# Block transposes of the quantised FFN weights moved from the PE and PSUM to crossbar DMA transposes on the SP queue

A Trainium2 kernel in raw Bass, reviewed for correctness before it was run.

## The reference

~~~python
import numpy as np
import jax
import jax.numpy as jnp
def _softmax(x, axis=-1):
    return jax.nn.softmax(x, axis=axis)
def _gelu(x):
    return jax.nn.gelu(x, approximate=True)
def _silu(x):
    return jax.nn.silu(x)
def _sigmoid(x):
    return jax.nn.sigmoid(x)
def _layernorm(x, axis=-1, eps=1e-05):
    m = jnp.mean(x, axis=axis, keepdims=True)
    v = jnp.var(x, axis=axis, keepdims=True)
    return (x - m) / jnp.sqrt(v + eps)
def _scatter_add(tgt, idx, src, axis=0):
    return tgt.at[idx].add(src)
def _segment_sum(src, seg, n):
    return jax.ops.segment_sum(src, seg, n)
kernel_name = 'mk_prb_d1_jaxref_r4_5f0852'
def setup_inputs(seed: int=0):
    np.random.seed(seed)
    _w = jnp.asarray
    def _L0_attn_setup():
        import jax, jax.numpy as jnp
        import numpy as np
        HIDDEN = 1024
        NUM_HEADS = 32
        HEAD_DIM = HIDDEN // NUM_HEADS
        THRESH = 0.001
        key = jax.random.key(seed)
        ks = jax.random.split(key, 9)
        w_std = 0.02
        x = jax.random.normal(ks[0], (4, 1024, HIDDEN), dtype=jnp.float32)
        Wq = jax.random.normal(ks[1], (HIDDEN, HIDDEN), dtype=jnp.float32) * w_std
        bq = jax.random.normal(ks[2], (HIDDEN,), dtype=jnp.float32) * w_std
        Wk = jax.random.normal(ks[3], (HIDDEN, HIDDEN), dtype=jnp.float32) * w_std
        bk = jax.random.normal(ks[4], (HIDDEN,), dtype=jnp.float32) * w_std
        Wv = jax.random.normal(ks[5], (HIDDEN, HIDDEN), dtype=jnp.float32) * w_std
        bv = jax.random.normal(ks[6], (HIDDEN,), dtype=jnp.float32) * w_std
        Wo = jax.random.normal(ks[7], (HIDDEN, HIDDEN), dtype=jnp.float32) * w_std
        bo = jax.random.normal(ks[8], (HIDDEN,), dtype=jnp.float32) * w_std
        return {'x': x, 'Wq': Wq, 'bq': bq, 'Wk': Wk, 'bk': bk, 'Wv': Wv, 'bv': bv, 'Wo': Wo, 'bo': bo}
    _L0_attn_in = _L0_attn_setup()
    def _L0_ffn_setup():
        import jax, jax.numpy as jnp
        import numpy as np
        H = 1024
        I = 3584
        G = 128
        def dequant(q, s, g=G):
            O, In = q.shape
            return (q.reshape(O, In // g, g).astype(s.dtype) * s[:, :, None]).reshape(O, In)
        key = jax.random.key(seed)
        ks = jax.random.split(key, 7)
        x = jax.random.normal(ks[0], (2, 512, H), dtype=jnp.float32)
        def mk_qlinear(kq, ksc, out_d, in_d):
            q = jax.random.randint(kq, (out_d, in_d), -8, 8, dtype=jnp.int32)
            s = jax.random.uniform(ksc, (out_d, in_d // G), dtype=jnp.float32, minval=0.005, maxval=0.02)
            return (q, s)
        gate_q, gate_s = mk_qlinear(ks[1], ks[2], I, H)
        up_q, up_s = mk_qlinear(ks[3], ks[4], I, H)
        down_q, down_s = mk_qlinear(ks[5], ks[6], H, I)
        return {'x': x, 'gate_q': gate_q, 'gate_s': gate_s, 'up_q': up_q, 'up_s': up_s, 'down_q': down_q, 'down_s': down_s}
    _L0_ffn_in = _L0_ffn_setup()
    _d = {'L0_attn_x': _L0_attn_in['x'], 'L0_attn_Wq': _L0_attn_in['Wq'], 'L0_attn_bq': _L0_attn_in['bq'], 'L0_attn_Wk': _L0_attn_in['Wk'], 'L0_attn_bk': _L0_attn_in['bk'], 'L0_attn_Wv': _L0_attn_in['Wv'], 'L0_attn_bv': _L0_attn_in['bv'], 'L0_attn_Wo': _L0_attn_in['Wo'], 'L0_attn_bo': _L0_attn_in['bo'], 'L0_ffn_gate_q': _L0_ffn_in['gate_q'], 'L0_ffn_gate_s': _L0_ffn_in['gate_s'], 'L0_ffn_up_q': _L0_ffn_in['up_q'], 'L0_ffn_up_s': _L0_ffn_in['up_s'], 'L0_ffn_down_q': _L0_ffn_in['down_q'], 'L0_ffn_down_s': _L0_ffn_in['down_s']}
    _x0 = _d['L0_attn_x']
    _d['L0_attn_x'] = jax.random.normal(jax.random.fold_in(jax.random.key(seed), 1), (4, 512, 1024), dtype=_x0.dtype)
    del _x0
    return _d
def reference(L0_attn_x, L0_attn_Wq, L0_attn_bq, L0_attn_Wk, L0_attn_bk, L0_attn_Wv, L0_attn_bv, L0_attn_Wo, L0_attn_bo, L0_ffn_gate_q, L0_ffn_gate_s, L0_ffn_up_q, L0_ffn_up_s, L0_ffn_down_q, L0_ffn_down_s):
    def _L0_attn_ref(x, Wq, bq, Wk, bk, Wv, bv, Wo, bo):
        import jax, jax.numpy as jnp
        import numpy as np
        HIDDEN = 1024
        NUM_HEADS = 32
        HEAD_DIM = HIDDEN // NUM_HEADS
        THRESH = 0.001
        B, S, Hd = x.shape
        H, D = (NUM_HEADS, HEAD_DIM)
        q = (x @ Wq.T + bq).reshape(B, S, H, D)
        k = (x @ Wk.T + bk).reshape(B, S, H, D)
        v = (x @ Wv.T + bv).reshape(B, S, H, D)
        inv_sqrt_d = np.float32(1.0 / np.sqrt(D))
        scores = jnp.einsum('bshd,bsgd->bshg', q, k) * inv_sqrt_d
        scores = jnp.where(scores > THRESH, scores, -jnp.inf)
        attn = jax.nn.softmax(scores, axis=-1)
        out = jnp.einsum('bshg,bsgd->bshd', attn, v).reshape(B, S, Hd)
        return out @ Wo.T + bo
    def _L0_ffn_ref(x, gate_q, gate_s, up_q, up_s, down_q, down_s):
        import jax, jax.numpy as jnp
        import numpy as np
        H = 1024
        I = 3584
        G = 128
        def dequant(q, s, g=G):
            O, In = q.shape
            return (q.reshape(O, In // g, g).astype(s.dtype) * s[:, :, None]).reshape(O, In)
        Wg = dequant(gate_q, gate_s)
        Wu = dequant(up_q, up_s)
        Wd = dequant(down_q, down_s)
        gate_score = jax.nn.silu(jnp.einsum('bsh,ih->bsi', x, Wg))
        intermediate = gate_score * jnp.einsum('bsh,ih->bsi', x, Wu)
        return jnp.einsum('bsi,hi->bsh', intermediate, Wd)
    x = L0_attn_x
    xn = _layernorm(x, axis=-1)
    x = x + _L0_attn_ref(xn, L0_attn_Wq, L0_attn_bq, L0_attn_Wk, L0_attn_bk, L0_attn_Wv, L0_attn_bv, L0_attn_Wo, L0_attn_bo) + _L0_ffn_ref(xn, L0_ffn_gate_q, L0_ffn_gate_s, L0_ffn_up_q, L0_ffn_up_s, L0_ffn_down_q, L0_ffn_down_s)
    return x
_drawn_inputs = setup_inputs
def setup_inputs(seed=0):
    import zlib
    import numpy as np
    out = dict(_drawn_inputs(seed))
    spreads = {}
    factors = {'L0_attn_Wq': 6.413,
     'L0_attn_bq': 8.0,
     'L0_attn_Wk': 6.279,
     'L0_attn_bk': 8.0,
     'L0_attn_Wv': 4.759,
     'L0_attn_bv': 8.0,
     'L0_attn_Wo': 4.758,
     'L0_attn_bo': 38.11}
    for name, (base, spread) in spreads.items():
        noise = np.random.default_rng([zlib.crc32(name.encode()), seed]).standard_normal(out[name].shape)
        drawn = base * np.exp(spread * noise) if base else spread * noise
        out[name] = jnp.asarray(drawn.astype(out[name].dtype))
    for name, factor in factors.items():
        out[name] = (out[name] * factor).astype(out[name].dtype)
    return out
~~~

## The kernel before

This version passed the check below.

Parts that the change does not touch are left out, as marked.

~~~python
from contextlib import ExitStack
import numpy as np
import concourse.bass as bass
from concourse import mybir
F32 = mybir.dt.float32
F16 = mybir.dt.float16
I32 = mybir.dt.int32
ALU = mybir.AluOpType
ACT = mybir.ActivationFunctionType
AX_X = mybir.AxisListType.X
P = 128
HI, LO = 0, 1
BANK = 512
def build(nc, x_in, Wq, bq, Wk, bk, Wv, bv, Wo, bo, gate_q, gate_s, up_q, up_s, down_q, down_s, out):
    B, S, H = x_in.shape
    T = B * S
    KT = H // P
    DH = 32
    NH = H // DH
    TG = P // DH
    GROUPS = P // TG
    INTER = gate_q.shape[0]
    NI = INTER // P
    TT = T // P
    HALF = T // 2
    CHUNK = T // 4
    CT = CHUNK // P
    EPS = 1e-5
    THRESH = 0.001
    INV_SQRT_D = float(np.float32(1.0 / np.sqrt(DH)))
    W_SCALE = 64.0
    W_UNSCALE = 1.0 / W_SCALE
# ... lines 33 to 35 left out
    ctx_dram = nc.dram_tensor("ctx_scratch", [TT, P, 2, KT, P], F16).ap()
    xt_dram = nc.dram_tensor("xt_scratch", [TT, P, 2, KT, P], F16).ap()
    with ExitStack() as whole:
        def sem(name):
            return whole.enter_context(nc.semaphore(name))
        def sb(stack, name, shape, dt):
            return stack.enter_context(nc.sbuf_tensor(name, shape, dt))
# ... lines 43 to 45 left out
        psum = whole.enter_context(nc.psum_tensor("banks", [P, 8, BANK], F32))
# ... lines 47 to 66 left out
        LOWER = 74 * 1024
# ... lines 68 to 129 left out
        pv_done = sem("pv_done")
        pv_out = [sem("pv_out_act"), sem("pv_out_dve")]
        ctx_hi = sem("ctx_hi")
        ctx_lo = sem("ctx_lo")
        ctx_stored = sem("ctx_stored")
        scales_loaded = sem("scales_loaded")
        xt_loaded = sem("xt_loaded")
        wo_loaded = [sem(f"wo_loaded{k}") for k in range(2)]
        wo_turned = sem("wo_turned")
        wo_hi = sem("wo_hi")
        wo_lo = sem("wo_lo")
        ctx_loaded = [sem(f"ctx_loaded{k}") for k in range(2)]
        proj_done = sem("proj_done")
        proj_out = sem("proj_out")
        q_loaded = [sem(f"q_loaded{k}") for k in range(3)]
        q_conv = [sem(f"q_conv{k}") for k in range(3)]
        q_turned = [sem(f"q_turned{k}") for k in range(3)]
        q_ready = [sem(f"q_ready{k}") for k in range(3)]
        gu_done = sem("gu_done")
        gu_first = sem("gu_first")
        gu_added = sem("gu_added")
        silu_done = sem("silu_done")
        h_done = sem("h_done")
        h_hi = sem("h_hi")
        h_lo = sem("h_lo")
        down_done = sem("down_done")
        down_copied = sem("down_copied")
        down_added = sem("down_added")
        tail_done = sem("tail_done")
        tail_added = sem("tail_added")
        res_loaded = [sem(f"res_loaded{k}") for k in range(4)]
        y_stored = sem("y_stored")
        anchors = sem("anchors")
        def anchor(eng):
            eng.sem_inc(anchors, 1)
        block = whole.enter_context(nc.Block())
        GATE, UP, DOWN = 0, 1, 2
        Q, K, V = 0, 1, 2
        STEPS = [["T0"], ["T1"], ["T2"], ["T3"], ["T4"], ["T5"], ["T6", "T7"], ["S0"], ["S1"], ["S2"],
                 ["S3"], ["T8"], ["T9"], ["T10"], ["T11"], ["X"], [], [], [], ["T12"], ["T13", "V0"],
                 ["T14", "V1"], ["T15", "V2"], ["V3"]]
        QUARTERS = len(STEPS)
        STATS_AT, ROOT_AT, NORM_AT, SHIFT_AT, EXP_AT, MASK_AT, DIVIDE_AT, P_AT = 6, 8, 9, 10, 11, 12, 13, 15
        CONTEXT_AT = 2
        LAST_UNITS = (QUARTERS - 2) // 2
        def walk(eng, first, body):
            first()
            body(1)
            with eng.Fori(2, TT - 1) as i:
                body(i)
            body(TT - 1)
            body(TT)
        NEXT_NORM = 18
        def opening(weights, first_x, quarter, next_norm, next_x):
# ... lines 184 to 194 left out
        def steps_of(i, s):
            for name in STEPS[s]:
                kind, n = name[0], int(name[1:] or 0)
                if kind == "X":
                    if not isinstance(i, int) or i + 1 < TT:
                        yield kind, n
                else:
# ... lines 202 to 214 left out
        BATCH_BANK = 2
        def pair(n):
            return psum[:, 4 + 2 * n:6 + 2 * n, :].rearrange("p b c -> p (b c)")
        X_TURN = 4
# ... lines 219 to 250 left out
        def batch_dest(eng, j, m):
# ... lines 252 to 255 left out
            if m >= 12:
                return probs_t[:, (m - 12) * 8 * P:(m - 11) * 8 * P]
            return turned[:, m // 4, :].rearrange("p (t x) -> p t x", x=NH)[:, :, 8 * (m % 4):8 * (m % 4) + 8]
        def batch_source(m):
            return batch_bank(m) if m >= 12 else batch_bank(m).rearrange("p (x t) -> p t x", t=P)
        FIRST_DOWN = 20
        EARLY = 16 - FIRST_DOWN // 2
        def downs(t, idx):
            if idx % 2:
                return
            if idx >= FIRST_DOWN and has_prev(t):
                yield 1, (idx - FIRST_DOWN) // 2
            if idx < FIRST_DOWN and not (isinstance(t, int) and t < 2):
                yield 2, EARLY + idx // 2
        def downs_before(t, idx):
            if idx > FIRST_DOWN:
                return 16 * (t - 1) + (idx - FIRST_DOWN + 1) // 2
            if isinstance(t, int) and t < 2:
                return 0
            return 16 * (t - 2) + (EARLY + (idx + 1) // 2)
        def adds_to(idx):
            return idx - 2 * (1 + idx // 16)
        def has_prev(t):
            return not (isinstance(t, int) and t == 0)
        def has_next(t):
            return not (isinstance(t, int) and t == NI - 1)
        OUT = -1
        LEAD = 11
        TAIL = [(NI - 2, d) for d in range(EARLY, 16)] + [(NI - 1, d) for d in range(LEAD)]
        for d in range(LEAD, 16):
            TAIL += [(OUT, d - LEAD), (NI - 1, d)]
        TAIL += [(OUT, u) for u in range(16 - LEAD, TT)]
        def by_pool(item):
            return item[1] % 3 == (1 if item[0] == OUT else 0)
        TAIL_FROM = 16 * (NI - 2) + EARLY
        TAIL_POOL = [item for item in TAIL if by_pool(item)]
        TAIL_FAST = [item for item in TAIL if not by_pool(item)]
        def made_by(items, half):
            return 1 + max(n for n, (t, d) in enumerate(items) if t == NI - 1 and d // 8 == half)
        TURN_UP, TURN_DOWN, TURN_GATE = 5, 11, 25
        AFTER_TURN = {(TURN_UP + 1) // 2 + EARLY, (TURN_DOWN + 1) // 2 + EARLY, (TURN_GATE + 1 - FIRST_DOWN) // 2}
        def halves_of(d):
            return (1, 0) if d in AFTER_TURN else (0, 1)
        CONV_DOWN, CONV_GATE, CONV_UP = 7, 21, 27
        LAST_USE = (30, 31, 29)
        def gu_pair(n):
            return psum[:, 2 * n:2 * n + 2, :].rearrange("p b c -> p (b c)")
        def turned_weights(mat, t):
            if mat == DOWN:
                return down_t[:, :, :, :].rearrange("p a k o -> p (a k o)")[:, bass.ds((t % 2) * KT * P, KT * P)]
            return gu_t[:, mat, :, :].rearrange("p k o -> p (k o)")
        h_flat = h_parts.rearrange("p a b c d -> p (a b c d)")
        def h_part(t, half, part):
            return h_flat[:, bass.ds((t % 2) * (4 * HALF) + (half * 2 + part) * HALF, HALF)]
        def tiles(eng, body):
            body(0)
            body(1)
            with eng.Fori(2, NI - 1) as t:
                body(t)
            body(NI - 1)
        @block.tensor
        def _(pe):
            mm, turn = nc.tensor.matmul, nc.tensor.transpose
            pe.wait_ge(const_ready, 2)
            def weights(w):
# ... lines 321 to 328 left out
                for k in range(KT):
                    last = turn(weight_pair(w)[:, k * P:(k + 1) * P], w_rows[:, w % 4, k * P:(k + 1) * P],
                                ident32[:])
                last.then_inc(w_turned, 1)
            def turn_x(i):
                pe.wait_ge(xn_ready, i + 1)
                if isinstance(i, int) and i == 0:
                    pe.wait_ge(w_hi, X_TURN - 2)
                    pe.wait_ge(w_lo, X_TURN - 2)
                elif isinstance(i, int) and i == 1:
                    pe.wait_ge(w_hi, 3 * KT - 2)
                    pe.wait_ge(w_lo, 3 * KT - 2)
                else:
                    pe.wait_ge(s_out, (i - 2) * 4 + 3)
                for k in range(KT):
                    last = turn(x_pair(i)[:, k * P:(k + 1) * P], x_tile[:, k * P:(k + 1) * P], ident32[:])
                last.then_inc(x_turned, 1)
            def project(i, s):
# ... lines 347 to 371 left out
            def scores(j, k):
                if k == 0:
                    pe.wait_ge(batch_out[0], j * 8 + 4)
                    pe.wait_ge(batch_out[1], j * 8 + 4)
                    wait_pos(pe, pv_out[0], j * 4)
                    wait_pos(pe, pv_out[1], j * 4)
                elif k >= 2:
                    pe.wait_ge(s_out, j * 4 + (k - 1))
# ... lines 380 to 384 left out
            def head_products(j, k):
# ... lines 386 to 389 left out
                elif k == 1:
# ... lines 391 to 393 left out
                    else:
                        pe.wait_ge(x_lo, min(j + 3, TT))
                        pe.wait_ge(x_hi, min(j + 3, TT))
                else:
                    pe.wait_ge(pv_out[0], j * 4 + (k - 1))
                    pe.wait_ge(pv_out[1], j * 4 + (k - 1))
                pe.wait_ge(batch_out[k % 2], j * 8 + (6 + k // 2 + 1))
                for n in range(8):
# ... lines 402 to 409 left out
            def turn_wo(n2):
                n, half = n2 // 2, n2 % 2
                pe.wait_ge(wo_loaded[n % 2], 16 * (n // 2 + 1))
                if n2 == 0:
                    pe.wait_ge(unit_copied, TT * 6)
                else:
                    pe.wait_ge(wo_hi, n2)
                    pe.wait_ge(wo_lo, n2)
                for k in range(4):
                    last = turn(psum[:, 1, k * P:(k + 1) * P],
                                wo_rows[:, n % 2, (4 * half + k) * P:(4 * half + k + 1) * P], ident32[:])
                last.then_inc(wo_turned, 1)
            def output_unit(n, ks):
# ... lines 423 to 431 left out
                for k in ks:
                    for m, (wp, cp) in enumerate(((HI, HI), (HI, LO), (LO, HI))):
                        last = mm(psum[:, output_bank(n), :], wo_t[:, wp, k, ho * P:(ho + 1) * P],
                                  ctx_t[c % 2][:, :, cp, k, :], start=(k == 0 and m == 0),
                                  stop=(k == KT - 1 and m == 2))
                if ks[-1] == KT - 1:
                    last.then_inc(proj_done, 1)
            def tile_2(i):
                for s in range(QUARTERS):
# ... lines 441 to 443 left out
                        if s < 2 * KT:
                            turn_wo(s)
                        if s >= 2:
                            output_unit(s // 2 - 1, range(4 * (s % 2), 4 * (s % 2) + 4))
                    for kind, n in steps_of(i, s):
                        if kind == "X":
                            turn_x(i + 1)
                        elif kind == "T":
                            batch(i - 1, n)
                        elif kind == "S":
                            scores(i - 1, n)
                        else:
                            head_products(i - 1, n)
            walk(pe, lambda: opening(weights, lambda: turn_x(0), first_quarter, lambda: None,
                             lambda: turn_x(1)), tile_2)
            def turn_q(mat, t, downs_made):
                pe.wait_ge(q_conv[mat], t + 1)
                wait_pos(pe, down_copied, 2 * downs_made - 1)
                bank = psum[:, 6, :].bitcast(F16)
                for k in range(KT):
                    last = turn(bank[:, k * P:(k + 1) * P], q_16[:, mat, k * P:(k + 1) * P], ident16[:])
                last.then_inc(q_turned[mat], 1)
            for n in range(LAST_UNITS, 4 * KT):
                if n == 4 * KT - 1:
                    pe.wait_ge(pv_out[0], TT * 4)
                    pe.wait_ge(pv_out[1], TT * 4)
                    turn_q(GATE, 0, 0)
                    pe.wait_ge(q_ready[GATE], 1)
                    turn_q(UP, 0, 0)
                output_unit(n, range(KT))
            def gate_up(t, idx):
                mat, g, half = idx // 16, idx // 2 % 8, idx % 2
                if idx in (0, 16):
                    pe.wait_ge(q_ready[mat], t + 1)
                if idx >= 3 or has_prev(t):
                    tile_of, before = (t, idx - 3) if idx >= 3 else (t - 1, LAST_USE[idx])
                    if before // 2 % 8:
                        pe.wait_ge(gu_added, tile_of * 28 + (adds_to(before) + 1))
                    else:
                        pe.wait_ge(gu_first, tile_of * 4 + (2 * (before // 16) + before % 2 + 1))
                for c in range(2):
                    for part in (HI, LO):
                        last = mm(psum[:, 2 * (idx % 3) + c, :], gu_t[:, mat, g, :],
                                  xt[:, (2 * half + c) * CT:(2 * half + c + 1) * CT, part, g, :],
                                  start=(part == HI), stop=(part == LO))
                last.then_inc(gu_done, 1)
            def down_operands(t, d):
                if d == 0:
                    pe.wait_ge(q_ready[DOWN], t + 1)
                if d % 8 == 0:
                    pe.wait_ge(h_lo, t * 2 + (d // 8 + 1))
            def down_half(bank, t, d, c):
                half, ho = d // 8, d % 8
                weights = down_t[:, :, :, :].rearrange("p a k o -> p (a k o)")
                for part in (HI, LO):
                    at = (t % 2) * (4 * HALF) + ((half * 2 + part) * HALF + c * BANK)
                    last = mm(psum[:, bank, :], weights[:, bass.ds((t % 2) * (KT * P) + ho * P, P)],
                              h_flat[:, bass.ds(at, BANK)], start=(part == HI), stop=(part == LO))
                return last
            def down(t, d, n, order, order_before, turned=None):
                down_operands(t, d)
                for c in order:
                    wait_pos(pe, down_copied, 2 * n + (order_before.index(c) - 1))
                    if c == 0 and turned:
                        pe.wait_ge(q_ready[turned[0]], turned[1])
                    down_half(6 + c, t, d, c).then_inc(down_done, 1)
            pe.wait_ge(proj_out, 4 * KT)
            pe.wait_ge(xt_loaded, 4 * 16)
            def tile(t):
                for idx in range(32):
                    gate_up(t, idx)
                    for back, d in downs(t, idx):
                        turned = {TURN_UP + 1: (UP, t + 1), TURN_DOWN + 1: (DOWN, t)}.get(idx)
                        if idx == TURN_GATE + 1 and has_next(t):
                            turned = (GATE, t + 2)
                        down(t - back, d, 16 * (t - back) + d, halves_of(d), halves_of((d - 1) % 16), turned)
                    if idx == TURN_UP and has_prev(t):
                        turn_q(UP, t, downs_before(t, idx))
                    if idx == TURN_DOWN and has_prev(t):
                        if isinstance(t, int) and t == 1:
                            pe.wait_ge(q_ready[UP], t + 1)
                        turn_q(DOWN, t - 1, downs_before(t, idx))
                    if idx == TURN_GATE and has_next(t):
                        turn_q(GATE, t + 1, downs_before(t, idx))
            tiles(pe, tile)
            turn_q(DOWN, NI - 1, TAIL_FROM)
            pe.wait_ge(q_ready[DOWN], NI)
            fast = slow = 0
            def turn_out(u, pair_at, done, halves):
                for k in range(KT):
                    last = turn(psum[:, pair_at + k // 4, (k % 4) * P:(k % 4 + 1) * P],
                                acc[:, u // 8, k, (u % 8) * P:(u % 8 + 1) * P], ident32[:])
                    if k == KT - 1 or (halves and k == KT // 2 - 1):
                        last.then_inc(done, 1)
            for t, d in TAIL:
                pool_n = TAIL_FROM + slow
                if t == OUT and d % 8 == 0:
                    pe.wait_ge(down_added, 2 + TAIL_FROM + made_by(TAIL_POOL, d // 8))
                    pe.wait_ge(tail_added, made_by(TAIL_FAST, d // 8))
                if by_pool((t, d)):
                    if t == OUT:
                        pe.wait_ge(down_copied, 2 * pool_n)
                        turn_out(d, 6, down_done, True)
                    else:
                        down(t, d, pool_n, (0, 1), (0, 1))
                    slow += 1
                else:
                    if fast < 3:
                        pe.wait_ge(gu_added, (NI - 1) * 28 + adds_to(LAST_USE[fast]) + 1)
                    else:
                        pe.wait_ge(tail_added, fast - 2)
# ... lines 555 to 562 left out
        def _(act):
            run = nc.scalar.activation
            def weights(w):
                act.wait_ge(w_turned, w + 1)
                run(wt[:, w // KT, HI, :, (w % KT) * P:(w % KT + 1) * P],
                    weight_pair(w).rearrange("p (k r) -> p k r", r=P), ACT.Copy,
                    scale=W_SCALE).then_inc(w_hi, 1)
            def root(i):
                act.wait_ge(ln_var, i + 1)
                run(ln_small[:, 3:4], ln_small[:, 2:3], ACT.Sqrt).then_inc(ln_std, 1)
            def x_part(i):
                act.wait_ge(x_turned, i + 1)
                wait_pos(act, xt_stored, i * 16 - 16)
                wait_pos(act, unit_done, i * 6 - 6)
                flat = xt_tile[:, :, :].rearrange("p a b -> p (a b)")
                run(flat[:, bass.ds((i % 2) * (2 * KT * P), KT * P)], x_pair(i), ACT.Copy).then_inc(x_hi, 1)
            def unit_part(i, u):
                act.wait_ge(unit_copied, i * 6 + (u + 1))
                if not isinstance(i, int) or i:
                    act.wait_ge(batch_done, i * 16 + (4 * (u // 2) - 12))
                dst, src = stack_view(u, HI), unit_view(u)
# ... lines 584 to 586 left out
            def batch_copy(j, m):
                act.wait_ge(batch_done, j * 16 + (m + 1))
                dst = batch_dest(act, j, m)
                run(dst, batch_source(m), ACT.Copy).then_inc(batch_out[0], 1)
            def scores_out(j, k):
                act.wait_ge(s_done, j * 4 + (k + 1))
# ... lines 593 to 599 left out
            def exponentials(j):
                act.wait_ge(shifted, j + 1)
                run(p_c[:], p_c[:], ACT.Exp).then_inc(exp_done, 1)
            def prob_hi(j, q):
                if q == 0:
# ... lines 605 to 609 left out
            def context_hi(j):
                act.wait_ge(pv_out[0], j * 4 + 4)
                act.wait_ge(pv_out[1], j * 4 + 4)
                wait_pos(act, ctx_stored, j * 16)
                run(ctx_parts[:, HI, :, :], ctx_32[:], ACT.Copy).then_inc(ctx_hi, 1)
            def head_copies(j, k):
                act.wait_ge(pv_done, j * 4 + (k + 1))
                if k == 0:
                    wait_pos(act, ctx_lo, j)
                block_copies(j, k, (0, 1), lambda d, s: run(d, s, ACT.Copy), pv_out[0])
            def wo_part(n2):
                act.wait_ge(wo_turned, n2 + 1)
                if n2 == 0:
                    act.wait_ge(unit_done, 6 * TT)
                run(wo_half(HI, n2), wo_bank(), ACT.Copy, scale=W_SCALE).then_inc(wo_hi, 1)
            def output_out(n):
                c, ho = n // KT, n % KT
                act.wait_ge(proj_done, n + 1)
                run(acc[:, c // 2, ho, (c % 2) * CHUNK:(c % 2 + 1) * CHUNK], psum[:, output_bank(n), :], ACT.Identity,
                    bias=bias_o[:, ho:ho + 1], scale=W_UNSCALE).then_inc(proj_out, 1)
            def tile_2(i):
                for s in range(QUARTERS):
                    if s == CONTEXT_AT and not (isinstance(i, int) and i == 1):
                        context_hi(i - 2)
                    if not projects(i):
                        if s < 2 * KT:
                            wo_part(s)
                        if s > 2 and s % 2:
                            output_out(s // 2 - 1)
                    for kind, n in steps_of(i, s):
# ... lines 640 to 645 left out
                        elif kind == "V":
                            head_copies(i - 1, n)
                    if s == ROOT_AT and (not isinstance(i, int) or i + 1 < TT):
                        root(i + 1)
                    if s == EXP_AT:
# ... lines 651 to 653 left out
                            prob_hi(i - 1, q)
                    if s % 4 == 3 and projects(i):
                        unit_part(i, s // 4)
                if not projects(i):
                    context_hi(i - 1)
            root(0)
            def first_quarter(s):
                if s % 4 == 0 and s:
                    unit_part(0, s // 4 - 1)
                if s == QUARTERS - 1:
                    unit_part(0, 5)
            walk(act, lambda: opening(weights, lambda: x_part(0), first_quarter, lambda: root(1),
                              lambda: x_part(1)), tile_2)
            def conv(mat, t):
                act.wait_ge(q_loaded[mat], t * 16 + 16)
                wait_pos(act, q_turned[mat], t)
                run(q_16[:, mat, :], q_raw[:, mat, :], ACT.Copy).then_inc(q_conv[mat], 1)
            def keep(mat, t):
                act.wait_ge(q_turned[mat], t + 1)
                if mat == GATE:
                    wait_pos(act, gu_done, t * 32 - 16)
                if mat == UP:
                    wait_pos(act, gu_done, t * 32)
                if mat == DOWN:
                    wait_pos(act, down_done, t * 32 - 32)
                run(turned_weights(mat, t), psum[:, 6, :].bitcast(F16), ACT.Copy)\
                    .then_inc(q_ready[mat], 1)
            act.wait_ge(xt_stored, 16 * TT)
            act.wait_ge(ctx_lo, TT)
            for n in range(LAST_UNITS, 4 * KT):
                if n == 4 * KT - 4:
                    conv(GATE, 0)
                    conv(UP, 0)
                if n == 4 * KT - 1:
                    keep(GATE, 0)
                    keep(UP, 0)
                output_out(n)
            act.wait_ge(scales_loaded, 3 * 16)
            def first_group(t, mat, half):
                acc_of, scale = (g_acc, gate_scale) if mat == GATE else (u_acc, up_scale)
                act.wait_ge(gu_done, t * 32 + (16 * mat + half + 1))
                if mat == UP:
                    wait_pos(act, h_done, t * 2 + (half - 1))
                else:
                    wait_pos(act, silu_done, t * 2 + (half - 1))
                anchor(act)
                run(acc_of[:, half, :], gu_pair((16 * mat + half) % 3), ACT.Copy,
                    scale=scale[:, :, :].rearrange("p t k -> p (t k)")[:, bass.ds(t * KT, 1)]).then_inc(gu_first, 1)
            def silu(t, half):
                act.wait_ge(gu_added, t * 28 + (12 + half + 1))
                wait_pos(act, h_lo, t * 2 + (half - 1))
                wait_pos(act, h_hi, t * 2 + (half - 1))
                run(h_sb[:, half, :], g_acc[:, half, :], ACT.Silu).then_inc(silu_done, 1)
            def hidden_hi(t, half):
                act.wait_ge(h_done, t * 2 + (half + 1))
                run(h_part(t, half, HI), h_sb[:, half, :], ACT.Copy).then_inc(h_hi, 1)
            def down_copy(t, d, n, order):
                scale = 1.0
                if not (isinstance(t, int) and t == OUT):
                    scale = down_scale[:, :, :].rearrange("p h t -> p (h t)")[:, bass.ds(t + (d % 8) * NI, 1)]
                act.wait_ge(down_added, n + 1)
                buffer = (n if isinstance(n, int) else d) % 2
                for m, c in enumerate(order):
                    act.wait_ge(down_done, 2 * n + (m + 1))
                    anchor(act)
                    run(down_tmp[:, buffer, c * BANK:(c + 1) * BANK], psum[:, 6 + c, :], ACT.Copy, scale=scale)\
                        .then_inc(down_copied, 1)
            def tile(t):
                for idx in range(32):
                    if idx in (0, 1, 16, 17):
                        first_group(t, idx // 16, idx % 2)
                    for back, d in downs(t, idx):
                        down_copy(t - back, d, 16 * (t - back) + d, halves_of(d))
                    if idx == TURN_UP and has_prev(t):
                        keep(UP, t)
                    if idx == CONV_DOWN and has_prev(t):
                        conv(DOWN, t - 1)
                    if idx == TURN_DOWN and has_prev(t):
                        keep(DOWN, t - 1)
                    if idx in (9, 13) and has_prev(t):
                        hidden_hi(t - 1, (idx - 9) // 4)
                    if idx in (19, 23):
                        silu(t, (idx - 19) // 4)
                    if idx == CONV_GATE and has_next(t):
                        conv(GATE, t + 1)
                    if idx == TURN_GATE and has_next(t):
                        keep(GATE, t + 1)
                    if idx == CONV_UP and has_next(t):
                        conv(UP, t + 1)
            tiles(act, tile)
            conv(DOWN, NI - 1)
            keep(DOWN, NI - 1)
            hidden_hi(NI - 1, 0)
            hidden_hi(NI - 1, 1)
            for n, (t, d) in enumerate(TAIL_POOL):
                down_copy(t, d, TAIL_FROM + n, (0, 1))
        @block.vector
        def _(dve):
            v = nc.vector
            def layer_stats(i):
                dve.wait_ge(x_loaded, i * 16 + 16)
                for c in range(2):
                    v.bn_stats(stats[:, c, :], x_tile[:, c * 512:(c + 1) * 512]).then_inc(ln_stats, 1)
                dve.wait_ge(ln_stats, i * 2 + 2)
                anchor(dve)
                v.bn_aggr(ln_small[:, 0:2], stats[:, :, :]).then_inc(ln_mv, 1)
                dve.wait_ge(ln_mv, i + 1)
                v.tensor_scalar(ln_small[:, 2:3], ln_small[:, 1:2], EPS, None, ALU.add).then_inc(ln_var, 1)
            def layer_norm(i):
                dve.wait_ge(ln_std, i + 1)
# ... lines 764 to 779 left out
            def unit_copy(i, u):
                dve.wait_ge(unit_done, i * 6 + (u + 1))
                wait_pos(dve, unit_lo, i * 6 + (u - 1))
                v.scalar_tensor_tensor(out=unit32[:, u % 2, :], in0=psum[:, u % 2, :], scalar=W_UNSCALE,
                                       in1=bias_qkv[:, u // 2, (u % 2) * BANK:(u % 2 + 1) * BANK],
                                       op0=ALU.mult, op1=ALU.add).then_inc(unit_copied, 1)
# ... lines 786 to 856 left out
            def add_group(t, idx):
                mat, g, half = idx // 16, idx // 2 % 8, idx % 2
                acc_of, scale = (g_acc, gate_scale) if mat == GATE else (u_acc, up_scale)
                before = 14 * mat + 2 * (g - 1) + half
                dve.wait_ge(gu_done, t * 32 + (idx + 1))
                if g == 1:
                    dve.wait_ge(gu_first, t * 4 + (2 * mat + half + 1))
# ... lines 864 to 873 left out
            def hidden_lo(t, half):
                dve.wait_ge(h_hi, t * 2 + (half + 1))
                v.tensor_tensor(h_part(t, half, LO), h_sb[:, half, :], h_part(t, half, HI), ALU.subtract)\
                    .then_inc(h_lo, 1)
            def tile(t):
                if has_prev(t):
                    hidden(t - 1, 0)
# ... lines 881 to 888 left out
            hidden(NI - 1, 1)
            dve.wait_ge(down_added, 2 + TAIL_FROM)
            for n, (t, d) in enumerate(TAIL_FAST):
                if n in (0, 2):
# ... lines 893 to 905 left out
        def _(pool):
            g = nc.gpsimd
            g.memset(ident32[:], 0.0).then_inc(const_mem, 1)
            g.memset(ident16[:], 0.0).then_inc(const_mem, 1)
            pool.wait_ge(const_mem, 2)
            for m in (ident32, ident16):
# ... lines 912 to 943 left out
            def add_down(at, half, ho):
                pool.wait_ge(down_copied, at * 2 + 2)
                pool.wait_ge(down_added, at + 1)
                buffer = (at if isinstance(at, int) else 8 * half + ho) % 2
# ... lines 948 to 954 left out
            for n, (t, d) in enumerate(TAIL_POOL):
                at = TAIL_FROM + n
                if t == OUT:
                    pool.wait_ge(down_copied, at * 2 + 2)
                    pool.wait_ge(res_loaded[d // 4], 16)
                    g.tensor_tensor(x_res[:, d, :], x_res[:, d, :], down_tmp[:, at % 2, :], ALU.add)\
# ... lines 961 to 964 left out
        def _(sp):
# ... lines 966 to 992 left out
            def store_context(j):
                sp.wait_ge(ctx_lo, j + 1)
                anchor(sp)
                sp.dma_start(ctx_dram.rearrange("t p a k c -> t p (a k c)")[bass.ds(j, 1), :, :]
                             .rearrange("t p c -> (t p) c"),
# ... lines 998 to 1006 left out
            def tile_2(i):
                if not isinstance(i, int) or i + 1 < TT:
                    load_x(i + 1)
                    store_xt(i + 1)
                if not projects(i):
                    for n in range(2, KT):
                        load_wo(n)
                    sp.wait_ge(unit_done, 6 * TT)
                    load_context(1)
                if isinstance(i, int) and i == TT - 1:
                    sp.wait_ge(unit_done, 6 * (TT - 1) + 2)
                    load_wo(0)
                    load_wo(1)
# ... lines 1020 to 1022 left out
            walk(sp, lambda: store_xt(1), tile_2)
            sp.wait_ge(ctx_stored, 16 * TT)
            sp.wait_ge(xt_stored, 16 * TT)
            sp.wait_ge(pv_done, 4 * TT)
            for dst, s_in in ((gate_scale, gate_s), (up_scale, up_s)):
                sp.dma_start(dst[:], s_in.rearrange("(t p) g -> p t g", p=P)).then_inc(scales_loaded, 16)
# ... lines 1029 to 1032 left out
                    load_context(c + 2)
                sp.dma_start(xt[:, c * CT:(c + 1) * CT, :, :, :].rearrange("p t a k c -> p t (a k c)"),
                             xt_dram[c * CT:(c + 1) * CT].rearrange("t p a k c -> p t (a k c)"))\
                    .then_inc(xt_loaded, 16)
            sp.wait_ge(proj_done, 3 * KT)
            def load_q(mat, t):
                wait_pos(sp, q_conv[mat], t)
                anchor(sp)
                if mat == DOWN:
                    sp.dma_start(q_raw[:, DOWN, :].rearrange("p (h i) -> p h i", i=P),
                                 down_q[:, bass.ds(t * P, P)].rearrange("(h p) i -> p h i", p=P))\
                        .then_inc(q_loaded[mat], 16)
                else:
                    src = gate_q if mat == GATE else up_q
                    sp.dma_start(q_raw[:, mat, :], src[bass.ds(t * P, P), :]).then_inc(q_loaded[mat], 16)
            for mat in (GATE, UP, DOWN):
                load_q(mat, 0)
            with sp.Fori(1, NI) as t:
                for mat in (GATE, UP, DOWN):
                    load_q(mat, t)
            sp.wait_ge(gu_done, NI * 32)
            for c in range(4):
                sp.dma_start(x_res[:, 4 * c:4 * c + 4, :],
                             x_rows[4 * c * P:4 * (c + 1) * P, :].rearrange("(t p) h -> p t h", p=P))\
                    .then_inc(res_loaded[c], 16)
            for u in range(TT):
                if by_pool((OUT, u)):
                    sp.wait_ge(down_added, 2 + TAIL_FROM + TAIL_POOL.index((OUT, u)) + 1)
                else:
                    sp.wait_ge(tail_added, TAIL_FAST.index((OUT, u)) + 1)
                sp.dma_start(out_rows[u * P:(u + 1) * P, :], x_res[:, u, :]).then_inc(y_stored, 16)
            sp.wait_ge(y_stored, 16 * TT)
_INS = ["L0_attn_x", "L0_attn_Wq", "L0_attn_bq", "L0_attn_Wk", "L0_attn_bk", "L0_attn_Wv", "L0_attn_bv",
        "L0_attn_Wo", "L0_attn_bo", "L0_ffn_gate_q", "L0_ffn_gate_s", "L0_ffn_up_q", "L0_ffn_up_s",
        "L0_ffn_down_q", "L0_ffn_down_s"]
_OUTS = [((4, 512, 1024), "float32")]
def kernel(**inputs):
    import numpy as _np
    import concourse.bacc as _bacc
    from concourse import mybir as _mybir
    from concourse.bass_utils import run_bass_kernel_spmd as _run
    nc = _bacc.Bacc("TRN2", target_bir_lowering=False, num_devices=1)
    arrays, args = {}, []
    for name in _INS:
        a = _np.ascontiguousarray(inputs[name])
        arrays[f"in_{name}_dram"] = a
        args.append(nc.dram_tensor(f"in_{name}_dram", a.shape, _mybir.dt.from_np(a.dtype), kind="ExternalInput").ap())
    for i, (shape, dtype) in enumerate(_OUTS):
        dt = _mybir.dt.from_np(_np.dtype(dtype))
        args.append(nc.dram_tensor(f"out_{i}_dram", shape, dt, kind="ExternalOutput").ap())
# ... lines 1083 to 1087 left out
~~~

## The change

The gate, up and down weight tiles must be transposed in 128x128 blocks before they serve as stationary operands. This version takes that work off the tensor engine and its PSUM bank 6, and also drops the ACT copies that evacuated the bank. SP instead issues one `dma_start_transpose` per matrix and tile, from `q_16` straight into `gu_t` or `down_t`, and `q_ready` now counts 16 per transpose. The half-order juggling around bank 6 in the down products goes away.

~~~diff
--- before.py
+++ after.py
@@ -142,9 +142,8 @@
         proj_done = sem("proj_done")
         proj_out = sem("proj_out")
         q_loaded = [sem(f"q_loaded{k}") for k in range(3)]
         q_conv = [sem(f"q_conv{k}") for k in range(3)]
-        q_turned = [sem(f"q_turned{k}") for k in range(3)]
         q_ready = [sem(f"q_ready{k}") for k in range(3)]
         gu_done = sem("gu_done")
         gu_first = sem("gu_first")
         gu_added = sem("gu_added")
@@ -291,12 +290,10 @@
         TAIL_POOL = [item for item in TAIL if by_pool(item)]
         TAIL_FAST = [item for item in TAIL if not by_pool(item)]
         def made_by(items, half):
             return 1 + max(n for n, (t, d) in enumerate(items) if t == NI - 1 and d // 8 == half)
-        TURN_UP, TURN_DOWN, TURN_GATE = 5, 11, 25
-        AFTER_TURN = {(TURN_UP + 1) // 2 + EARLY, (TURN_DOWN + 1) // 2 + EARLY, (TURN_GATE + 1 - FIRST_DOWN) // 2}
         def halves_of(d):
-            return (1, 0) if d in AFTER_TURN else (0, 1)
+            return (0, 1)
         CONV_DOWN, CONV_GATE, CONV_UP = 7, 21, 27
         LAST_USE = (30, 31, 29)
         def gu_pair(n):
             return psum[:, 2 * n:2 * n + 2, :].rearrange("p b c -> p (b c)")
@@ -455,27 +452,14 @@
                         else:
                             head_products(i - 1, n)
             walk(pe, lambda: opening(weights, lambda: turn_x(0), first_quarter, lambda: None,
                              lambda: turn_x(1)), tile_2)
-            def turn_q(mat, t, downs_made):
-                pe.wait_ge(q_conv[mat], t + 1)
-                wait_pos(pe, down_copied, 2 * downs_made - 1)
-                bank = psum[:, 6, :].bitcast(F16)
-                for k in range(KT):
-                    last = turn(bank[:, k * P:(k + 1) * P], q_16[:, mat, k * P:(k + 1) * P], ident16[:])
-                last.then_inc(q_turned[mat], 1)
             for n in range(LAST_UNITS, 4 * KT):
-                if n == 4 * KT - 1:
-                    pe.wait_ge(pv_out[0], TT * 4)
-                    pe.wait_ge(pv_out[1], TT * 4)
-                    turn_q(GATE, 0, 0)
-                    pe.wait_ge(q_ready[GATE], 1)
-                    turn_q(UP, 0, 0)
                 output_unit(n, range(KT))
             def gate_up(t, idx):
                 mat, g, half = idx // 16, idx // 2 % 8, idx % 2
                 if idx in (0, 16):
-                    pe.wait_ge(q_ready[mat], t + 1)
+                    pe.wait_ge(q_ready[mat], 16 * t + 16)
                 if idx >= 3 or has_prev(t):
                     tile_of, before = (t, idx - 3) if idx >= 3 else (t - 1, LAST_USE[idx])
                     if before // 2 % 8:
                         pe.wait_ge(gu_added, tile_of * 28 + (adds_to(before) + 1))
@@ -488,9 +472,9 @@
                                   start=(part == HI), stop=(part == LO))
                 last.then_inc(gu_done, 1)
             def down_operands(t, d):
                 if d == 0:
-                    pe.wait_ge(q_ready[DOWN], t + 1)
+                    pe.wait_ge(q_ready[DOWN], 16 * t + 16)
                 if d % 8 == 0:
                     pe.wait_ge(h_lo, t * 2 + (d // 8 + 1))
             def down_half(bank, t, d, c):
                 half, ho = d // 8, d % 8
@@ -499,36 +483,24 @@
                     at = (t % 2) * (4 * HALF) + ((half * 2 + part) * HALF + c * BANK)
                     last = mm(psum[:, bank, :], weights[:, bass.ds((t % 2) * (KT * P) + ho * P, P)],
                               h_flat[:, bass.ds(at, BANK)], start=(part == HI), stop=(part == LO))
                 return last
-            def down(t, d, n, order, order_before, turned=None):
+            def down(t, d, n, order, order_before):
                 down_operands(t, d)
                 for c in order:
                     wait_pos(pe, down_copied, 2 * n + (order_before.index(c) - 1))
-                    if c == 0 and turned:
-                        pe.wait_ge(q_ready[turned[0]], turned[1])
                     down_half(6 + c, t, d, c).then_inc(down_done, 1)
             pe.wait_ge(proj_out, 4 * KT)
+            pe.wait_ge(pv_out[0], TT * 4)
+            pe.wait_ge(pv_out[1], TT * 4)
             pe.wait_ge(xt_loaded, 4 * 16)
             def tile(t):
                 for idx in range(32):
                     gate_up(t, idx)
                     for back, d in downs(t, idx):
-                        turned = {TURN_UP + 1: (UP, t + 1), TURN_DOWN + 1: (DOWN, t)}.get(idx)
-                        if idx == TURN_GATE + 1 and has_next(t):
-                            turned = (GATE, t + 2)
-                        down(t - back, d, 16 * (t - back) + d, halves_of(d), halves_of((d - 1) % 16), turned)
-                    if idx == TURN_UP and has_prev(t):
-                        turn_q(UP, t, downs_before(t, idx))
-                    if idx == TURN_DOWN and has_prev(t):
-                        if isinstance(t, int) and t == 1:
-                            pe.wait_ge(q_ready[UP], t + 1)
-                        turn_q(DOWN, t - 1, downs_before(t, idx))
-                    if idx == TURN_GATE and has_next(t):
-                        turn_q(GATE, t + 1, downs_before(t, idx))
+                        down(t - back, d, 16 * (t - back) + d, halves_of(d), halves_of((d - 1) % 16))
             tiles(pe, tile)
-            turn_q(DOWN, NI - 1, TAIL_FROM)
-            pe.wait_ge(q_ready[DOWN], NI)
+            pe.wait_ge(q_ready[DOWN], 16 * NI)
             fast = slow = 0
             def turn_out(u, pair_at, done, halves):
                 for k in range(KT):
                     last = turn(psum[:, pair_at + k // 4, (k % 4) * P:(k % 4 + 1) * P],
@@ -665,29 +637,16 @@
             walk(act, lambda: opening(weights, lambda: x_part(0), first_quarter, lambda: root(1),
                               lambda: x_part(1)), tile_2)
             def conv(mat, t):
                 act.wait_ge(q_loaded[mat], t * 16 + 16)
-                wait_pos(act, q_turned[mat], t)
+                wait_pos(act, q_ready[mat], 16 * t)
                 run(q_16[:, mat, :], q_raw[:, mat, :], ACT.Copy).then_inc(q_conv[mat], 1)
-            def keep(mat, t):
-                act.wait_ge(q_turned[mat], t + 1)
-                if mat == GATE:
-                    wait_pos(act, gu_done, t * 32 - 16)
-                if mat == UP:
-                    wait_pos(act, gu_done, t * 32)
-                if mat == DOWN:
-                    wait_pos(act, down_done, t * 32 - 32)
-                run(turned_weights(mat, t), psum[:, 6, :].bitcast(F16), ACT.Copy)\
-                    .then_inc(q_ready[mat], 1)
             act.wait_ge(xt_stored, 16 * TT)
             act.wait_ge(ctx_lo, TT)
             for n in range(LAST_UNITS, 4 * KT):
                 if n == 4 * KT - 4:
                     conv(GATE, 0)
                     conv(UP, 0)
-                if n == 4 * KT - 1:
-                    keep(GATE, 0)
-                    keep(UP, 0)
                 output_out(n)
             act.wait_ge(scales_loaded, 3 * 16)
             def first_group(t, mat, half):
                 acc_of, scale = (g_acc, gate_scale) if mat == GATE else (u_acc, up_scale)
@@ -723,27 +682,20 @@
                     if idx in (0, 1, 16, 17):
                         first_group(t, idx // 16, idx % 2)
                     for back, d in downs(t, idx):
                         down_copy(t - back, d, 16 * (t - back) + d, halves_of(d))
-                    if idx == TURN_UP and has_prev(t):
-                        keep(UP, t)
                     if idx == CONV_DOWN and has_prev(t):
                         conv(DOWN, t - 1)
-                    if idx == TURN_DOWN and has_prev(t):
-                        keep(DOWN, t - 1)
                     if idx in (9, 13) and has_prev(t):
                         hidden_hi(t - 1, (idx - 9) // 4)
                     if idx in (19, 23):
                         silu(t, (idx - 19) // 4)
                     if idx == CONV_GATE and has_next(t):
                         conv(GATE, t + 1)
-                    if idx == TURN_GATE and has_next(t):
-                        keep(GATE, t + 1)
                     if idx == CONV_UP and has_next(t):
                         conv(UP, t + 1)
             tiles(act, tile)
             conv(DOWN, NI - 1)
-            keep(DOWN, NI - 1)
             hidden_hi(NI - 1, 0)
             hidden_hi(NI - 1, 1)
             for n, (t, d) in enumerate(TAIL_POOL):
                 down_copy(t, d, TAIL_FROM + n, (0, 1))
@@ -1044,13 +996,38 @@
                         .then_inc(q_loaded[mat], 16)
                 else:
                     src = gate_q if mat == GATE else up_q
                     sp.dma_start(q_raw[:, mat, :], src[bass.ds(t * P, P), :]).then_inc(q_loaded[mat], 16)
+            def turn_q(mat, t):
+                sp.wait_ge(q_conv[mat], t + 1)
+                if mat == GATE and has_prev(t):
+                    sp.wait_ge(gu_done, t * 32 - 16)
+                if mat == UP and has_prev(t):
+                    sp.wait_ge(gu_done, t * 32)
+                if mat == DOWN and not (isinstance(t, int) and t < 2):
+                    sp.wait_ge(down_done, t * 32 - 32)
+                anchor(sp)
+                sp.dma_start_transpose(turned_weights(mat, t).rearrange("p (k o) -> p k o", o=P),
+                                       q_16[:, mat, :]).then_inc(q_ready[mat], 16)
             for mat in (GATE, UP, DOWN):
                 load_q(mat, 0)
-            with sp.Fori(1, NI) as t:
-                for mat in (GATE, UP, DOWN):
-                    load_q(mat, t)
+            turn_q(GATE, 0)
+            turn_q(UP, 0)
+            def tile(t):
+                load_q(GATE, t + 1)
+                load_q(UP, t + 1)
+                if has_prev(t):
+                    turn_q(DOWN, t - 1)
+                    load_q(DOWN, t)
+                turn_q(GATE, t + 1)
+                turn_q(UP, t + 1)
+            tile(0)
+            tile(1)
+            with sp.Fori(2, NI - 1) as t:
+                tile(t)
+            turn_q(DOWN, NI - 2)
+            load_q(DOWN, NI - 1)
+            turn_q(DOWN, NI - 1)
             sp.wait_ge(gu_done, NI * 32)
             for c in range(4):
                 sp.dma_start(x_res[:, 4 * c:4 * c + 4, :],
                              x_rows[4 * c * P:4 * (c + 1) * P, :].rearrange("(t p) h -> p t h", p=P))\
~~~

## The check

The check is the build for the chip, then a run in the instruction-level simulator with its race detector on. The run must end, and the outputs must be finite and agree with the reference within bounds. The ways it can end:

A. it passes
B. a data race: two accesses to the same memory (SBUF, PSUM or DRAM) that nothing orders, a PSUM bank conflict among them
C. a semaphore race: a wait that different increments can meet, or an increment or clear that is not ordered with a wait and can change what the wait sees
D. deadlock or hang: instructions wait on each other for ever, whether the build finds the cycle, the simulator stops, or the run times out
E. NaN or inf turns up in an output or on the way
F. wrong values: finite, but they differ from the reference by more than the check allows
G. a read of memory that was never written or still holds another tile's data, or an access out of bounds
H. the build refuses the kernel: no space, an operand or instruction that the hardware rules do not allow, or a check of the builder such as low-precision accumulation
I. the chip stops the program with an error

## The review, before the run

**q_16 (ACT writes, the DMA reads).** `turn_q` starts after `sp.wait_ge(q_conv[mat], t + 1)`. The next `conv` overwrites only after `wait_pos(act, q_ready[mat], 16 * t)`, the full count of every earlier transpose. So two transposes of one matrix are never in flight together, and their partial increments cannot mix. `q_raw` is still guarded by `wait_pos(sp, q_conv[mat], t)`.

**gu_t (the DMA writes, PE reads).** GATE t+1 waits for gu_done 32t+16, which is the last gate product of tile t. UP t+1 waits for 32(t+1). PE waits for `16 * t + 16` at idx 0 and 16. Safe.

**down_t (two slots).** `turn_q(DOWN, t)` waits for down_done 32(t-1). Each tile makes 16 downs with two increments, in order, so tile t-2 has finished with the slot. In the loop's first trip DOWN 1 waits for 0, which is right because slot 1 is fresh. PE waits for `q_ready[DOWN]` at d==0, and for 448 = 16*28 before the tail.

**Trip counts on SP.** GATE and UP are loaded and turned at 0, then at t+1 for t=0..26. DOWN is loaded at 0, 1..26 and 27. It is turned at 0..25 inside `tile`, then at 26 and 27. That is 28 of each.

**Deadlock, since SP now blocks in order.** In SP tile t, the GATE and UP loads need convs from ACT tile t-1. `turn_q(DOWN, t-1)` needs ACT idx 7 of tile t. That conv needs DOWN t-1 loaded and DOWN t-2 turned, both in SP tile t-1. PE reaches idx 7 with GATE t, also turned in SP tile t-1. GATE t+1 needs ACT idx 21 and gu_done 32t+16. UP t+1 needs ACT idx 27 and 32t+32, while PE does not need UP t+1 until idx 16 of tile t+1. At the end DOWN 27 needs down_done 832 = 26*32, reached at PE tile 27 idx 18. No cycle.

**First write into gu_t.** This moves earlier: conv 0 runs at ACT n==28, where `keep` ran at 31. ACT has by then waited for `xt_stored`, `ctx_lo` and proj_done 28, and SP for `ctx_stored` and `pv_done`. Only units 28 to 31 remain. The old `keep` already wrote gu_t with no wait for unit 31's reads of `wo_t` and `ctx_t[1]`, so gu_t cannot overlap those.

**PSUM.** Bank 6 has lost the transposes. The `pv_out` waits now stand before the tile loop, so banks 4 to 7 are free for gate_up and down. With the fixed order (0, 1), half 0 waits for 2n-1 and half 1 for 2n, matching ACT's copy order. The tail's pool downs keep the same waits, and its fast items use the gate/up pairs behind `gu_added`.

**Orderings PE used to get from q_ready.** `hidden_hi` reuses h_parts slots after ACT has copied the downs of tile t-3 in its own program order, so nothing relied on `keep`.

**Layout and rules.** The old block k gave [p, k, o] = q_16[o, mat, 128k+p]. A 128x1024 transpose into a `p k o` view should give the same when row 128k+p goes to block k, partition p. The DMA page of the Trainium skill asks for HWDGE, a 2-byte dtype, an SBUF destination, 32-byte alignment and partitions in multiples of 16. Fp16, 128 partitions and 2 KiB blocks on SP satisfy that. Every transpose comes from the one SP stream, so the page's hazard of two transposing streams does not arise. The integers are exact in fp16.

**Least trust:** `sp.dma_start_transpose(turned_weights(mat, t).rearrange("p (k o) -> p k o", o=P), ...)`. Its 3-D output from a 2-D source, and the register-held `down_t` offset, rest on the builder's accepted forms, which the visible code does not show. A refusal, or another block order, would come from here.

Chances: A 0.70, B 0.04, C 0.02, D 0.04, E 0.01, F 0.06, G 0.02, H 0.10, I 0.01.

Forecast: A

## The result

The version passed the check. It also gave the right result on a Trainium2 chip.

## An earlier try

An earlier version of this change deadlocked:

~~~text
DeadlockException: Deadlock detected!
simulate(): machine quiescent with 5 timeline(s) still parked — deadlock:
  core 0 I-3191: parked on SemWait { wait: SyncWait { sync_type: semaphore, id: 162, ant_name: Some("q_ready0"), wait_mode: sem_ge_imm, wait_value: Some(32), wait_reg: None }, receive_overhead_ns: 12 }
  core 0 I-5335: parked on SemWait { wait: SyncWait { sync_type: semaphore, id: 165, ant_name: Some("gu_done"), wait_mode: sem_ge_imm, wait_value: Some(33), wait_reg: None }, receive_overhead_ns: 4 }
  core 0 I-6764: parked on SemWait { wait: SyncWait { sync_type: semaphore, id: 165, ant_name: Some("gu_done"), wait_mode: sem_ge_imm, wait_value: Some(35), wait_reg: None }, receive_overhead_ns: 11 }
  core 0 I-7532: parked on SemWait { wait: SyncWait { sync_type: semaphore, id: 173, ant_name: Some("down_copied"), wait_mode: sem_ge_reg, wait_value: None, wait_reg: Some("Pool_tmp_7528") }, receive_overhead_ns: 8 }
  core 0 I-7904: parked on SemWait { wait: SyncWait { sync_type: semaphore, id: 161, ant_name: Some("q_conv2"), wait_mode: sem_ge_imm, wait_value: Some(1), wait_reg: None }, receive_overhead_ns: 0 }
  Core 0: ACT waits for PE, PE waits for SP, SP waits for ACT.
[cut]
~~~

From that version to this one:

~~~diff
--- before.py
+++ after.py
@@ -1009,26 +1009,29 @@
                 sp.dma_start_transpose(turned_weights(mat, t).rearrange("p (k o) -> p k o", o=P),
                                        q_16[:, mat, :]).then_inc(q_ready[mat], 16)
             for mat in (GATE, UP, DOWN):
                 load_q(mat, 0)
             turn_q(GATE, 0)
             turn_q(UP, 0)
             def tile(t):
                 load_q(GATE, t + 1)
                 load_q(UP, t + 1)
-                turn_q(DOWN, t)
-                load_q(DOWN, t + 1)
+                if has_prev(t):
+                    turn_q(DOWN, t - 1)
+                    load_q(DOWN, t)
                 turn_q(GATE, t + 1)
                 turn_q(UP, t + 1)
             tile(0)
             tile(1)
             with sp.Fori(2, NI - 1) as t:
                 tile(t)
+            turn_q(DOWN, NI - 2)
+            load_q(DOWN, NI - 1)
             turn_q(DOWN, NI - 1)
             sp.wait_ge(gu_done, NI * 32)
             for c in range(4):
                 sp.dma_start(x_res[:, 4 * c:4 * c + 4, :],
                              x_rows[4 * c * P:4 * (c + 1) * P, :].rearrange("(t p) h -> p t h", p=P))\
                     .then_inc(res_loaded[c], 16)
             for u in range(TT):
                 if by_pool((OUT, u)):
                     sp.wait_ge(down_added, 2 + TAIL_FROM + TAIL_POOL.index((OUT, u)) + 1)
~~~

## Why

**Order of SP's blocking steps.** The earlier try shows where the change was fragile. Its `tile(t)` ran `turn_q(DOWN, t)` before `turn_q(GATE, t + 1)`. Place the three engines at the first trip.

- SP stands in `tile(0)` at `turn_q(DOWN, 0)`, whose first line waits for `q_conv[DOWN]` to reach 1. `turn_q(GATE, 1)` comes later in the same body.
- The increment SP needs is `conv(DOWN, t - 1)` on ACT. With `has_prev(t)` and `CONV_DOWN` = 7, the first such call is at idx 7 of ACT tile 1. Before it, at idx 0, ACT runs `first_group(1, GATE, 0)`, which waits for gu_done 1\*32 + 1 = 33.
- That increment belongs to `gate_up(1, 0)` on PE, which first waits `q_ready[mat], 16 * t + 16` = 32. Only `turn_q(GATE, 1)` supplies it.

The tool parks the three on `q_conv2` 1, `gu_done` 33 and `q_ready0` 32, and prints "ACT waits for PE, PE waits for SP, SP waits for ACT." The other `gu_done` wait, 35, matches 32 + 2 + 1, the third gate product of tile 1.

The passing version turns DOWN one tile late: `if has_prev(t): turn_q(DOWN, t - 1)`. Its conv stands at idx 7 of ACT tile t. PE reaches that far with GATE t, which SP turned in tile t-1, and it needs UP t only at idx 16.

The slot between the loads and `turn_q(GATE, t + 1)` is also a latest point. With DOWN t-1 placed behind GATE t+1, SP would wait for `conv(GATE, t + 1)` at ACT idx 21. Before that, ACT copies `down(t-1, 0)` at idx 20, and PE issues that product only after `q_ready[DOWN]` 16t. That would close another cycle (not run).

**q_16 and DMA counts.** `wait_pos(act, q_ready[mat], 16 * t)` requires the full count of every earlier transpose of that matrix before `q_16` is rewritten. The next `turn_q` waits for that conv. So one transpose per semaphore is in flight, and partial increments cannot mix. Left in the old unit, `t` rather than `16 * t`, this wait could pass on a partial count, and the order would then rest on ACT's earlier waits for products that PE issued behind its own full `q_ready` waits (not run).

**gu_t and down_t.** GATE t+1 waits for gu_done 32t+16 and UP t+1 for 32t+32, the last products that use the old weights. `turn_q(DOWN, t)` waits for down_done 32(t-1), the end of tile t-2, which used the same slot. An UP wait 16 lower could write under live stationary reads, since `conv(UP, t + 1)` stands at ACT idx 27, before the last UP products of tile t are known to be done. A GATE wait 16 lower would still be covered by `conv(GATE, t + 1)` at idx 21, which follows ACT's wait for gu_done 32t+18 (neither was run).

**Trip ends.** DOWN is turned at 0 to 25 in `tile`, then at 26 and 27 after the loop, 28 in all. PE's final wait is 16\*28 = 448.

**PSUM banks 6 and 7.** With the transposes gone, `halves_of` always gives `(0, 1)`. Half 0 waits for down_copied 2n-1 and half 1 for 2n, in ACT's copy order. The `pv_out` waits now stand ahead of the tile loop.

**Layout.** The passing comparison shows that the 3-D destination view gives the same block order as the old PE transposes.

**Not settled.** Whether the `pv_out` waits are needed, given other waits in lines left out, was not run. The result alone does not show how much timing slack the chip had, or whether the change saves time.

## On a chip

The version also gave the right result on a Trainium2 chip, so the block order and the single transposing stream held there in the run reported. By the DMA page of the Trainium skill, two transposing streams in flight together can corrupt both outputs silently. In the code shown all `dma_start_transpose` calls come from SP, so that hazard does not arise.

## The review in hindsight

The forecast was right, and the deciding step was the deadlock paragraph headed "since SP now blocks in order". It put `turn_q(DOWN, t-1)` against ACT idx 7 of tile t and saw that PE gets there with GATE t "also turned in SP tile t-1". That is the link whose absence stopped the earlier try.

Two points were weaker. The paragraph argued for a general tile t and did not work the first trips, where `has_prev` drops the DOWN step and DOWN 0 is loaded ahead of `tile(0)`. It also tested only the order as written: moving DOWN t-1 ahead of GATE t, as in the earlier try, or behind GATE t+1 closes a cycle, so this order deserved the title of least trusted place more than the transpose's 3-D view did.

The argument on the earlier write to `gu_t` covers only what unit 31 reads: `ctx_t[1]` and the `ho` = 7 slices of `wo_t`. The new transposes can also overlap units 28 to 30, which read other `ho` slices. The race detector found nothing there.

## What to carry to other kernels

When work moves from engines that each wait only for their own needs to one queue that blocks in order, list that queue's steps. For each step, find the trip and index at which its producer runs, and check that nothing the producer needs is issued later on the same queue. A transfer whose source is converted in the next tile must stand behind whatever that tile needs from the same queue to reach the conversion, as the earlier try showed. When a count of one per step becomes a DMA count, scale every wait to the full 16 and, unless each wait takes the total of all transfers in flight on its semaphore, keep one transfer per semaphore in flight, since partial DMA counts say nothing about which bytes have landed.
